# Bilinear interactions of gathered embedding fields feeding a three-layer MLP

A Trainium2 kernel in raw Bass, and a series of changes to it. Each change is traced through the code, then its result is given.

Pool gathers 32 embedding fields into the `rows` ring, the scalar engine doubles each row, and the tensor engine transposes a field into a slot of the PSUM `ring`. Embeddings and pair weights are split into a rounded part, copied by the scalar engine, and a remainder, subtracted by the vector engine, so that each of the 256 blocks is two FP32R matmuls per half batch. The vector engine multiplies each block by `xT` into the `prod` ring, and `sum_group` adds four products at a time into `zacc` through the `pick` matrix. Three dense layers then reuse `ring` and `xT`. Every order between engines is an explicit semaphore count, and the tables `FIELD_USE`, `BLOCK_USE` and `USER` say which use of a `ring` slot must be finished before its next one.

## The inputs

The reference program's inputs, by name, type and shape:

~~~text
dense_ctx: float32 [1024, 16]
ids: int32 [1024, 32]
tbl_0: float32 [125000, 64]
tbl_1: float32 [1000, 64]
tbl_2: float32 [125000, 64]
tbl_3: float32 [12500, 64]
tbl_4: float32 [125000, 64]
tbl_5: float32 [12500, 64]
tbl_6: float32 [1250, 64]
tbl_7: float32 [1000, 64]
tbl_8: float32 [12500, 64]
tbl_9: float32 [1000, 64]
tbl_10: float32 [12500, 64]
tbl_11: float32 [1000, 64]
tbl_12: float32 [12500, 64]
tbl_13: float32 [1250, 64]
tbl_14: float32 [1250, 64]
tbl_15: float32 [12500, 64]
tbl_16: float32 [12500, 64]
tbl_17: float32 [1000, 64]
tbl_18: float32 [12500, 64]
tbl_19: float32 [1250, 64]
tbl_20: float32 [1250, 64]
tbl_21: float32 [1000, 64]
tbl_22: float32 [1250, 64]
tbl_23: float32 [1250, 64]
tbl_24: float32 [1250, 64]
tbl_25: float32 [1250, 64]
tbl_26: float32 [1000, 64]
tbl_27: float32 [1000, 64]
tbl_28: float32 [1000, 64]
tbl_29: float32 [1000, 64]
tbl_30: float32 [1000, 64]
tbl_31: float32 [1000, 64]
W_top1: float32 [512, 512]
b_top1: float32 [512]
W_top2: float32 [512, 256]
b_top2: float32 [256]
W_top3: float32 [256, 1]
L0_rec_W: float32 [496, 64, 64]
~~~

## The kernel

This version passes the check below.

~~~python
import concourse.bass as bass
from concourse import mybir
from contextlib import ExitStack
FP32 = mybir.dt.float32
INT32 = mybir.dt.int32
ALU = mybir.AluOpType
ACT = mybir.ActivationFunctionType
FP32R = mybir.dt.float32r
BATCH, FIELDS, DIM, DENSE = 1024, 32, 64, 16
PAIRS = FIELDS * (FIELDS - 1) // 2
HID1, HID2 = 512, 256
PART = 128
HALF = 512
HALVES = BATCH // HALF
TILES = BATCH // PART
LEVELS = FIELDS // 2
KT = 4
O1, O2 = HID1 // PART, HID2 // PART
TURNS = [[(i, m) for m in range((i + 1) // 2, LEVELS)] for i in reversed(range(FIELDS))]
FIRST = [sum(len(t) for t in TURNS[:n]) for n in range(FIELDS + 1)]
BLOCKS = [b for t in TURNS for b in t]
NB = len(BLOCKS)
GROUP = 4
GROUPS = NB // GROUP
GROUPS_PER_KT = GROUPS // KT
CHUNK = 4
LAG = 3
AHEAD = 4
LRING, PRING, ROWRING, XRING, RAWRING = 3, 8, 4, 3, 2
def pair_row(i, j):
    return i * (2 * FIELDS - i - 1) // 2 + j - i - 1
def chunks(n):
    return (len(TURNS[n]) + CHUNK - 1) // CHUNK
def weights_chunk(n, c, size=CHUNK):
    first = DIM * (n % 2) if c == 0 else PART * size * c
    return slice(first, PART * min(len(TURNS[n]), size * (c + 1)))
CHUNKS_BEFORE = [sum(chunks(k) for k in range(n)) for n in range(FIELDS + 1)]
def group_after(b):
    done = b - LAG
    return done // GROUP if done >= 0 and done % GROUP == GROUP - 1 else None
def prepared_after(n):
    late = max(0, len(TURNS[n]) - AHEAD)
    return max([k for k in range(late + 1) if group_after(FIRST[n] + k) is not None][-1:] or [late])
PREPARED_AFTER = [None] + [prepared_after(n) for n in range(1, FIELDS - 1)] + [None]
def ring_uses():
    u, of_field, of_block = 2, [0, 1], []
    for n, turn in enumerate(TURNS):
        for k in range(len(turn)):
            of_block.append(u)
            u += 1
            if k == PREPARED_AFTER[n]:
                of_field.append(u)
                u += 1
    return of_field, of_block, u
FIELD_USE, BLOCK_USE, TOP_USE = ring_uses()
USER = {**{u: ("field", n) for n, u in enumerate(FIELD_USE)}, **{u: ("block", b) for b, u in enumerate(BLOCK_USE)}}
def groups_left():
    return [g for g in range(GROUPS) if GROUP * g + GROUP - 1 + LAG >= NB]
def place(b):
    g = b // GROUP
    return g // GROUPS_PER_KT, 32 * (b % GROUP) + 2 * (g % GROUPS_PER_KT)
def top1_runs(n):
    runs = {}
    for b in range(FIRST[n], FIRST[n + 1]):
        i, m = BLOCKS[b]
        part, at = place(b)
        for two in range(2):
            if 2 * m + two > i:
                runs.setdefault((part, b % GROUP, two), []).append((at + two, pair_row(i, 2 * m + two)))
    return [(part, *rows[0], len(rows)) for (part, _, _), rows in runs.items()]
def build(nc, dense_ctx, ids, tables, W_top1, b_top1, W_top2, b_top2, W_top3, W, y):
    ctx = ExitStack()
    with ctx:
        def sb(name, shape, dt=FP32):
            return ctx.enter_context(nc.sbuf_tensor(name, shape, dt))
        def sem(name):
            return ctx.enter_context(nc.semaphore(name))
        ids_sb = sb("ids_sb", [PART, TILES, FIELDS], INT32)
        dense_sb = sb("dense_sb", [PART, TILES, DENSE])
        rows = sb("rows", [PART, ROWRING, TILES, 2, DIM])
        xT = sb("xT", [PART, LEVELS, BATCH])
        xsplit = sb("xsplit", [PART, XRING, 2, BATCH], FP32R)
        wraw = sb("wraw", [PART, RAWRING, LEVELS * PART])
        wsplit = sb("wsplit", [PART, 2, LEVELS * PART], FP32R)
        prod = sb("prod", [PART, PRING, BATCH])
        w1 = sb("w1", [PART, KT, HID1])
        w1d = sb("w1d", [DENSE, HID1])
        w2 = sb("w2", [PART, O1, HID2])
        w3 = sb("w3", [PART, O2])
        b1 = sb("b1", [PART, O1])
        b2 = sb("b2", [PART, O2])
        zT = sb("zT", [PART, KT, BATCH])
        denseT = sb("denseT", [DENSE, BATCH])
        ident = sb("ident", [PART, PART])
        pick = sb("pick", [PART, 62])
        h1T, h2T = xT[:, 0:O1, :], xT[:, O1:O1 + O2, :]
        ysb = xT[0:1, O1 + O2, :]
        ring = ctx.enter_context(nc.psum_tensor("ring", [PART, LRING, HALVES, HALF], FP32))
        zacc = ctx.enter_context(nc.psum_tensor("zacc", [PART, HALVES, HALF], FP32))
        ids_in = sem("ids_in")
        dense_in = sem("dense_in")
        consts_in = sem("consts_in")
        w1_in = sem("w1_in")
        w1_zeroed = sem("w1_zeroed")
        pads_zeroed = sem("pads_zeroed")
        w_in = [sem(f"w_in{r}") for r in range(RAWRING)]
        w_high = sem("w_high")
        w_low = sem("w_low")
        rows_in = [sem(f"rows_in{r}") for r in range(ROWRING)]
        ident_zeroed = sem("ident_zeroed")
        ident_made = sem("ident_made")
        pick_zeroed = sem("pick_zeroed")
        pick_made = sem("pick_made")
        rows_twice = sem("rows_twice")
        x_transposed = sem("x_transposed")
        x_high = sem("x_high")
        x_low = sem("x_low")
        x_ready = sem("x_ready")
        dense_transposed = sem("dense_transposed")
        dense_ready = sem("dense_ready")
        left_ready = sem("left_ready")
        prod_ready = sem("prod_ready")
        groups_summed = sem("groups_summed")
        z_ready = sem("z_ready")
        h1_summed = sem("h1_summed")
        h1_ready = sem("h1_ready")
        h2_summed = sem("h2_summed")
        h2_ready = sem("h2_ready")
        y_summed = sem("y_summed")
        y_ready = sem("y_ready")
        y_out = sem("y_out")
        W1_DMAS = sum(len(top1_runs(n)) for n in range(FIELDS))
        block = ctx.enter_context(nc.Block())
        @block.sync
        def _(sp):
            sp.dma_start(ids_sb[:, :, :], ids.rearrange("(t p) f -> p t f", p=PART)).then_inc(ids_in, 16)
            for n in range(1, FIELDS):
                i = FIELDS - 1 - n
                at = DIM * (1 - i % 2)
                old = n - RAWRING
                if old >= 1:
                    sp.wait_ge(w_low, CHUNKS_BEFORE[old + 1])
                for two in range(2):
                    sp.dma_start(
                        wraw[DIM * two:DIM * two + DIM, n % RAWRING, at:at + n * DIM].rearrange("d (p e) -> d p e", e=DIM),
                        W[pair_row(i, i + 1):pair_row(i, i + 1) + n, :, :].rearrange("p d e -> d p e"),
                    ).then_inc(w_in[n % RAWRING], 16)
                if n == 1:
                    sp.dma_start(dense_sb[:, :, :], dense_ctx.rearrange("(t p) k -> p t k", p=PART)).then_inc(dense_in, 16)
                    sp.wait_ge(w1_zeroed, 1)
                for part, partition, row, count in top1_runs(n):
                    sp.dma_start(w1[partition:partition + 2 * (count - 1) + 1:2, part, :],
                                 W_top1[row:row + 2 * GROUP * (count - 1) + 1:2 * GROUP, :]).then_inc(w1_in, 16)
            sp.dma_start(w1d[:, :], W_top1[PAIRS:PAIRS + DENSE, :]).then_inc(consts_in, 16)
            sp.dma_start(w2[:, :, :], W_top2.rearrange("(k p) n -> p k n", p=PART)).then_inc(consts_in, 16)
            sp.dma_start(w3[:, :], W_top3.rearrange("(k p) n -> p (k n)", p=PART),
                         allow_slow_non_contiguous=True).then_inc(consts_in, 16)
            sp.dma_start(b1[:, :], b_top1.rearrange("(k p) -> p k", p=PART),
                         allow_slow_non_contiguous=True).then_inc(consts_in, 16)
            sp.dma_start(b2[:, :], b_top2.rearrange("(k p) -> p k", p=PART),
                         allow_slow_non_contiguous=True).then_inc(consts_in, 16)
            sp.wait_ge(y_ready, 1)
            sp.dma_start(y.rearrange("b n -> n b"), ysb).then_inc(y_out, 16)
            sp.wait_ge(y_out, 16)
        @block.gpsimd
        def _(pool):
            nc.gpsimd.memset(ident[:, :], 0.0).then_inc(ident_zeroed, 1)
            pool.wait_ge(ident_zeroed, 1)
            nc.gpsimd.affine_select(out=ident[:, :], in_=ident[:, :], compare_op=ALU.not_equal, fill=1.0,
                                    base=0, pattern=[[-1, PART]], channel_multiplier=1).then_inc(ident_made, 1)
            pool.wait_ge(ids_in, 16)
            for n in range(FIELDS):
                f = FIELDS - 1 - n
                if n >= ROWRING:
                    pool.wait_ge(x_transposed, n - ROWRING + 1)
                for t in range(TILES):
                    nc.gpsimd.indirect_dma_start(
                        rows[:, n % ROWRING, t, 0, :], None, tables[f][:, :],
                        bass.IndirectOffsetOnAxis(ap=ids_sb[:, t, f:f + 1], axis=0),
                    ).then_inc(rows_in[n % ROWRING], 16)
        @block.tensor
        def _(pe):
            def wait_ring(u):
                if u < LRING:
                    return
                kind, k = USER[u - LRING]
                if kind == "block":
                    pe.wait_ge(prod_ready, k + 1)
                else:
                    pe.wait_ge(x_low, k + 1)
                    pe.wait_ge(x_ready, k + 1)
            def transpose_field(n):
                u = FIELD_USE[n]
                pe.wait_ge(rows_twice, n + 1)
                wait_ring(u)
                for t in range(TILES):
                    at = PART * (t % (TILES // HALVES))
                    last = nc.tensor.transpose(ring[:, u % LRING, t // (TILES // HALVES), at:at + PART],
                                               rows[:, n % ROWRING, t, :, :].rearrange("p a d -> p (a d)"), ident[:, :])
                last.then_inc(x_transposed, 1)
            def sum_group(g):
                part, k = g // GROUPS_PER_KT, g % GROUPS_PER_KT
                pe.wait_ge(prod_ready, GROUP * g + GROUP)
                if k == 0 and part > 0:
                    pe.wait_ge(z_ready, part)
                for h in range(HALVES):
                    for q in range(GROUP):
                        last = nc.tensor.matmul(zacc[32 * q:32 * q + 32, h, :], pick[:, 30 - 2 * k:62 - 2 * k],
                                                prod[:, (GROUP * g + q) % PRING, HALF * h:HALF * h + HALF],
                                                start=(k == 0), stop=(k == GROUPS_PER_KT - 1), skip_group_check=True)
                last.then_inc(groups_summed, 1)
            pe.wait_ge(ident_made, 1)
            pe.wait_ge(dense_in, 16)
            for t in range(TILES):
                at = PART * (t % (TILES // HALVES))
                last = nc.tensor.transpose(zacc[0:DENSE, t // (TILES // HALVES), at:at + PART], dense_sb[:, t, :], ident[:, :])
            last.then_inc(dense_transposed, 1)
            transpose_field(0)
            transpose_field(1)
            pe.wait_ge(dense_ready, 1)
            pe.wait_ge(pads_zeroed, 1)
            pe.wait_ge(pick_made, 2)
            for n, turn in enumerate(TURNS):
                if turn:
                    pe.wait_ge(x_low, n + 1)
                for k in range(len(turn)):
                    b = FIRST[n] + k
                    u = BLOCK_USE[b]
                    if k % CHUNK == 0:
                        pe.wait_ge(w_low, CHUNKS_BEFORE[n] + k // CHUNK + 1)
                    wait_ring(u)
                    for part in range(2):
                        for h in range(HALVES):
                            last = nc.tensor.matmul(ring[:, u % LRING, h, :], wsplit[:, n % 2, PART * k:PART * k + PART],
                                                    xsplit[:, n % XRING, 1 - part, HALF * h:HALF * h + HALF],
                                                    start=(part == 0), stop=(part == 1))
                    last.then_inc(left_ready, 1)
                    if k == PREPARED_AFTER[n]:
                        transpose_field(n + 1)
                    g = group_after(b)
                    if g is not None:
                        sum_group(g)
            for g in groups_left():
                sum_group(g)
            pe.wait_ge(prod_ready, NB)
            pe.wait_ge(w1_in, 16 * W1_DMAS)
            pe.wait_ge(consts_in, 16 * 5)
            for o in range(O1):
                cols = slice(PART * o, PART * o + PART)
                if o >= LRING:
                    pe.wait_ge(h1_ready, o - LRING + 1)
                for h in range(HALVES):
                    at = slice(HALF * h, HALF * h + HALF)
                    nc.tensor.matmul(ring[:, o % LRING, h, :], w1d[:, cols], denseT[:, at], start=True, stop=False)
                    for k in range(KT):
                        if o == 0 and h == 0:
                            pe.wait_ge(z_ready, k + 1)
                        last = nc.tensor.matmul(ring[:, o % LRING, h, :], w1[:, k, cols], zT[:, k, at],
                                                start=False, stop=(k == KT - 1))
                last.then_inc(h1_summed, 1)
            for o in range(O2):
                for h in range(HALVES):
                    for k in range(O1):
                        if o == 0 and h == 0:
                            pe.wait_ge(h1_ready, max(k, 1) + 1)
                        last = nc.tensor.matmul(ring[:, (O1 + o) % LRING, h, :], w2[:, k, PART * o:PART * o + PART],
                                                h1T[:, k, HALF * h:HALF * h + HALF], start=(k == 0), stop=(k == O1 - 1))
                last.then_inc(h2_summed, 1)
            for k in range(O2):
                pe.wait_ge(h2_ready, k + 1)
                for h in range(HALVES):
                    last = nc.tensor.matmul(ring[0:1, (O1 + O2) % LRING, h, :], w3[:, k:k + 1],
                                            h2T[:, k, HALF * h:HALF * h + HALF], start=(k == 0), stop=(k == O2 - 1))
            last.then_inc(y_summed, 1)
        @block.vector
        def _(dve):
            nc.vector.memset(pick[:, :], 0.0).then_inc(pick_zeroed, 1)
            nc.vector.memset(wsplit[:, 1, 0:DIM].bitcast(FP32), 0.0).then_inc(pads_zeroed, 1)
            nc.vector.memset(w1[:, :, :], 0.0).then_inc(w1_zeroed, 1)
            dve.wait_ge(pick_zeroed, 1)
            nc.vector.memset(pick[0:DIM, 30:31], 1.0).then_inc(pick_made, 1)
            nc.vector.memset(pick[DIM:PART, 31:32], 1.0).then_inc(pick_made, 1)
            def weights_low(n, c):
                dve.wait_ge(w_high, n)
                cols = weights_chunk(n, c)
                nc.vector.tensor_tensor(wsplit[DIM:PART, n % 2, cols], wraw[DIM:PART, n % RAWRING, cols],
                                        wsplit[DIM:PART, n % 2, cols].bitcast(FP32), ALU.subtract).then_inc(w_low, 1)
            def field_low(n):
                dve.wait_ge(x_high, n + 1)
                dve.wait_ge(x_ready, n + 1)
                u = FIELD_USE[n]
                nc.vector.tensor_tensor(xsplit[:, n % XRING, 1, :], ring[:, u % LRING, :, :].rearrange("p h c -> p (h c)"),
                                        xsplit[:, n % XRING, 0, :].bitcast(FP32), ALU.subtract).then_inc(x_low, 1)
            weights_low(1, 0)
            field_low(0)
            field_low(1)
            for n, turn in enumerate(TURNS):
                for k, (i, m) in enumerate(turn):
                    b = FIRST[n] + k
                    u = BLOCK_USE[b]
                    dve.wait_ge(left_ready, b + 1)
                    if k == 0:
                        dve.wait_ge(x_ready, n + 1)
                    if b >= PRING:
                        dve.wait_ge(groups_summed, (b - PRING) // GROUP + 1)
                    nc.vector.tensor_tensor(prod[:, b % PRING, :], ring[:, u % LRING, :, :].rearrange("p h c -> p (h c)"),
                                            xT[:, m, :], ALU.mult).then_inc(prod_ready, 1)
                    if n + 1 < FIELDS:
                        for c in range(chunks(n + 1)):
                            if k == min(CHUNK * c, len(turn) - 1):
                                weights_low(n + 1, c)
                    if k == PREPARED_AFTER[n]:
                        field_low(n + 1)
        @block.scalar
        def _(act):
            def copy_rows(n):
                act.wait_ge(rows_in[n % ROWRING], 16 * TILES * (n // ROWRING + 1))
                nc.scalar.copy(rows[:, n % ROWRING, :, 1, :], rows[:, n % ROWRING, :, 0, :]).then_inc(rows_twice, 1)
            def copy_field(n):
                u = FIELD_USE[n]
                act.wait_ge(x_transposed, n + 1)
                if n >= XRING:
                    act.wait_ge(left_ready, FIRST[n - XRING + 1])
                flat = ring[:, u % LRING, :, :].rearrange("p h c -> p (h c)")
                nc.scalar.copy(xsplit[:, n % XRING, 0, :], flat).then_inc(x_high, 1)
                f = FIELDS - 1 - n
                half = slice(DIM * (f % 2), DIM * (f % 2) + DIM)
                nc.scalar.copy(xT[half, f // 2, :], flat[half, :]).then_inc(x_ready, 1)
            def weights_high(n):
                i = FIELDS - 1 - n
                act.wait_ge(w_in[n % RAWRING], 32 * ((n - 1) // RAWRING + 1))
                if n > 2:
                    act.wait_ge(left_ready, FIRST[n - 1])
                cols = slice(DIM * (1 - i % 2), PART * len(TURNS[n]))
                nc.scalar.copy(wsplit[:, n % 2, cols], wraw[:, n % RAWRING, cols]).then_inc(w_high, 1)
            def copy_part(g):
                part = g // GROUPS_PER_KT
                act.wait_ge(groups_summed, g + 1)
                nc.scalar.copy(zT[:, part, :], zacc[:, :, :].rearrange("p h c -> p (h c)")).then_inc(z_ready, 1)
            weights_high(1)
            act.wait_ge(dense_transposed, 1)
            nc.scalar.copy(denseT[:, :], zacc[0:DENSE, :, :].rearrange("p h c -> p (h c)")).then_inc(dense_ready, 1)
            copy_rows(0)
            copy_field(0)
            copy_rows(1)
            copy_field(1)
            for n, turn in enumerate(TURNS):
                if turn and n + 1 < FIELDS:
                    weights_high(n + 1)
                    copy_rows(n + 1)
                for k in range(len(turn)):
                    if k == PREPARED_AFTER[n]:
                        copy_field(n + 1)
                    g = group_after(FIRST[n] + k)
                    if g is not None and g % GROUPS_PER_KT == GROUPS_PER_KT - 1:
                        copy_part(g)
            copy_part(GROUPS - 1)
            act.wait_ge(consts_in, 16 * 5)
            for o in range(O1):
                act.wait_ge(h1_summed, o + 1)
                nc.scalar.activation(h1T[:, o, :], ring[:, o % LRING, :, :].rearrange("p h c -> p (h c)"), ACT.Relu,
                                     bias=b1[:, o:o + 1]).then_inc(h1_ready, 1)
            for o in range(O2):
                act.wait_ge(h2_summed, o + 1)
                nc.scalar.activation(h2T[:, o, :], ring[:, (O1 + o) % LRING, :, :].rearrange("p h c -> p (h c)"), ACT.Relu,
                                     bias=b2[:, o:o + 1]).then_inc(h2_ready, 1)
            act.wait_ge(y_summed, 1)
            nc.scalar.copy(ysb, ring[0:1, (O1 + O2) % LRING, :, :].rearrange("p h c -> p (h c)")).then_inc(y_ready, 1)
TABLES = [f"tbl_{f}" for f in range(FIELDS)]
INPUTS = ["dense_ctx", "ids", *TABLES, "W_top1", "b_top1", "W_top2", "b_top2", "W_top3", "L0_rec_W"]
def kernel(**inputs):
    import numpy as np
    import concourse.bacc as bacc
    from concourse.bass_utils import run_bass_kernel_spmd
    nc = bacc.Bacc("TRN2", target_bir_lowering=False, num_devices=1)
    arrays, aps = {}, {}
    for name in INPUTS:
        a = np.ascontiguousarray(inputs[name])
        arrays[f"in_{name}"] = a
        aps[name] = nc.dram_tensor(f"in_{name}", a.shape, mybir.dt.from_np(a.dtype), kind="ExternalInput").ap()
    y = nc.dram_tensor("out_y", (BATCH, 1), FP32, kind="ExternalOutput").ap()
    build(nc, aps["dense_ctx"], aps["ids"], [aps[t] for t in TABLES], aps["W_top1"], aps["b_top1"],
          aps["W_top2"], aps["b_top2"], aps["W_top3"], aps["L0_rec_W"], y)
    r = run_bass_kernel_spmd(nc, [arrays], core_ids=[0])
    return r.results[0]["out_y"]
~~~

## The check

Each version is built for the chip and then run in the instruction-level simulator with its race detector on. The run must end, and the outputs must be finite and agree with the reference within bounds. A version can fail by a data race (a PSUM bank conflict among them), a semaphore race, a deadlock, NaN or inf, wrong values, a read of memory that it has not written, or a refusal by the build. The simulator fills memory that was never written with NaN and refuses most reads of bytes that still belong to an earlier tile.

## Change 1, to the kernel above

~~~diff
--- before.py
+++ after.py
@@ -25,6 +25,7 @@
 GROUPS_PER_KT = GROUPS // KT
 CHUNK = 4
 LAG = 3
+POOL_FROM = 24
 AHEAD = 4
 LRING, PRING, ROWRING, XRING, RAWRING = 3, 8, 4, 3, 2
 def pair_row(i, j):
@@ -106,6 +107,7 @@
         w_in = [sem(f"w_in{r}") for r in range(RAWRING)]
         w_high = sem("w_high")
         w_low = sem("w_low")
+        w_low_pool = sem("w_low_pool")
         rows_in = [sem(f"rows_in{r}") for r in range(ROWRING)]
         ident_zeroed = sem("ident_zeroed")
         ident_made = sem("ident_made")
@@ -138,7 +140,9 @@
                 i = FIELDS - 1 - n
                 at = DIM * (1 - i % 2)
                 old = n - RAWRING
-                if old >= 1:
+                if old >= POOL_FROM:
+                    sp.wait_ge(w_low_pool, old - POOL_FROM + 1)
+                elif old >= 1:
                     sp.wait_ge(w_low, CHUNKS_BEFORE[old + 1])
                 for two in range(2):
                     sp.dma_start(
@@ -169,8 +173,19 @@
             nc.gpsimd.affine_select(out=ident[:, :], in_=ident[:, :], compare_op=ALU.not_equal, fill=1.0,
                                     base=0, pattern=[[-1, PART]], channel_multiplier=1).then_inc(ident_made, 1)
             pool.wait_ge(ids_in, 16)
+            def weights_low(n):
+                pool.wait_ge(w_high, n)
+                cols = weights_chunk(n, 0, LEVELS)
+                nc.gpsimd.tensor_tensor(wsplit[DIM:PART, n % 2, cols], wraw[DIM:PART, n % RAWRING, cols],
+                                        wsplit[DIM:PART, n % 2, cols].bitcast(FP32), ALU.subtract).then_inc(w_low_pool, 1)
+            def gathered(n):
+                pool.wait_ge(rows_in[n % ROWRING], 16 * TILES * (n // ROWRING + 1))
             for n in range(FIELDS):
                 f = FIELDS - 1 - n
+                if n - ROWRING >= POOL_FROM:
+                    gathered(n - 1)
+                    weights_low(n - ROWRING)
+                    pool.wait_ge(w_low_pool, n - ROWRING - POOL_FROM + 1)
                 if n >= ROWRING:
                     pool.wait_ge(x_transposed, n - ROWRING + 1)
                 for t in range(TILES):
@@ -178,6 +193,9 @@
                         rows[:, n % ROWRING, t, 0, :], None, tables[f][:, :],
                         bass.IndirectOffsetOnAxis(ap=ids_sb[:, t, f:f + 1], axis=0),
                     ).then_inc(rows_in[n % ROWRING], 16)
+            gathered(FIELDS - 1)
+            for n in range(FIELDS - ROWRING, FIELDS):
+                weights_low(n)
         @block.tensor
         def _(pe):
             def wait_ring(u):
@@ -226,7 +244,9 @@
                 for k in range(len(turn)):
                     b = FIRST[n] + k
                     u = BLOCK_USE[b]
-                    if k % CHUNK == 0:
+                    if n >= POOL_FROM and k == 0:
+                        pe.wait_ge(w_low_pool, n - POOL_FROM + 1)
+                    if n < POOL_FROM and k % CHUNK == 0:
                         pe.wait_ge(w_low, CHUNKS_BEFORE[n] + k // CHUNK + 1)
                     wait_ring(u)
                     for part in range(2):
@@ -305,7 +325,7 @@
                         dve.wait_ge(groups_summed, (b - PRING) // GROUP + 1)
                     nc.vector.tensor_tensor(prod[:, b % PRING, :], ring[:, u % LRING, :, :].rearrange("p h c -> p (h c)"),
                                             xT[:, m, :], ALU.mult).then_inc(prod_ready, 1)
-                    if n + 1 < FIELDS:
+                    if n + 1 < POOL_FROM:
                         for c in range(chunks(n + 1)):
                             if k == min(CHUNK * c, len(turn) - 1):
                                 weights_low(n + 1, c)
~~~

For fields from `POOL_FROM` = 24 on, the change moves the `wsplit` subtraction from the vector engine to Pool, counted by `w_low_pool` and interleaved with the gathers. Two things are to be checked: whether each `w_low_pool` wait in the tensor and sync blocks counts the field whose `wsplit` or `wraw` it guards, and whether no Pool wait in `gathered` or `weights_low` depends on work queued behind it.

`w_low_pool` rises once per field, 24 to 31, and `weights_chunk(n, 0, LEVELS)` spans a whole field. The tensor block waits for `n - POOL_FROM + 1`: 1 for field 24, 8 for field 31. Refilling `wraw` for field 26, the sync block has `old` = 24 and waits for 1; for field 25 it has `old` = 23 and waits for `w_low` at `CHUNKS_BEFORE[24]`, which the vector engine still reaches. Each wait counts the field it guards.

In iteration 28 `gathered(27)` waits for gathers already issued. `weights_low(24)` needs `w_high` at 24, raised at the start of turn 23. `weights_low` in iteration n needs the start of turn n - 5, hence gathers up to field n - 5 and any Pool remainders up to field n - 6, all queued earlier. The last four calls follow all gathers, and `weights_high(f)` needs blocks through turn f - 2, transposes through field f - 1 and remainders through f - 2, which stand ahead on Pool.

Each Q7 core takes its instructions in order, so `gathered` shows that earlier gathers have left the cores, and the wait on `w_low_pool` holds the next gathers until the subtraction is complete.

Verdict: it passes the check.

Result: the version passed the check.

## Change 2, to the kernel above

~~~diff
--- before.py
+++ after.py
@@ -24,9 +24,9 @@
 GROUPS = NB // GROUP
 GROUPS_PER_KT = GROUPS // KT
 CHUNK = 4
-LAG = 3
+LAG = 2
 AHEAD = 4
-LRING, PRING, ROWRING, XRING, RAWRING = 3, 8, 4, 3, 2
+LRING, PRING, ROWRING, XRING, RAWRING = 3, 5, 5, 3, 3
 def pair_row(i, j):
     return i * (2 * FIELDS - i - 1) // 2 + j - i - 1
 def chunks(n):
@@ -137,9 +137,8 @@
             for n in range(1, FIELDS):
                 i = FIELDS - 1 - n
                 at = DIM * (1 - i % 2)
-                old = n - RAWRING
-                if old >= 1:
-                    sp.wait_ge(w_low, CHUNKS_BEFORE[old + 1])
+                if n - RAWRING >= 1:
+                    sp.wait_ge(w_low, CHUNKS_BEFORE[n - RAWRING + 1])
                 for two in range(2):
                     sp.dma_start(
                         wraw[DIM * two:DIM * two + DIM, n % RAWRING, at:at + n * DIM].rearrange("d (p e) -> d p e", e=DIM),
@@ -282,7 +281,9 @@
             nc.vector.memset(pick[DIM:PART, 31:32], 1.0).then_inc(pick_made, 1)
             def weights_low(n, c):
                 dve.wait_ge(w_high, n)
-                cols = weights_chunk(n, c)
+                i = FIELDS - 1 - n
+                first = DIM * (1 - i % 2) if c == 0 else PART * CHUNK * c
+                cols = slice(first, PART * min(len(TURNS[n]), CHUNK * (c + 1)))
                 nc.vector.tensor_tensor(wsplit[DIM:PART, n % 2, cols], wraw[DIM:PART, n % RAWRING, cols],
                                         wsplit[DIM:PART, n % 2, cols].bitcast(FP32), ALU.subtract).then_inc(w_low, 1)
             def field_low(n):
~~~

The change sets `LAG` to 2, resizes the `prod`, `rows` and `wraw` rings to 5, 5 and 3 slots, and writes two expressions inline. Two things are to be checked: whether the product that reuses a `prod` slot waits only for a `groups_summed` count the tensor engine can reach without that product, and whether the `w_in` and `w_low` waits count the right use of each of three `wraw` slots.

Product b overwrites product b - 5 and waits for `(b - PRING) // GROUP + 1` groups; for b = 4g + 5 that includes group g. With `LAG` = 2 the tensor engine calls `sum_group(g)` after block 4g + 5, and the call waits for `prod_ready` at 4g + 4, which means products up to 4g + 3. Block 4g + 5, and a transpose directly after it, wait for `ring` uses three back, all earlier than that block. Their products and `field_low` calls stand before product 4g + 5 on the vector engine, so the count is reached without that product.

Field n adds 32 to `w_in[n % RAWRING]`. `32 * ((n - 1) // RAWRING + 1)` is 32 for fields 1 to 3 and 64 for fields 4 to 6, the first and second use of each slot. A refill for field n waits for `CHUNKS_BEFORE[n - RAWRING + 1]`, every chunk through field n - 3, and `weights_low` itself follows `w_high`, so both readers of the slot are done. The rings still take 65,536 bytes per partition, and `DIM * (1 - i % 2)` equals `DIM * (n % 2)` because i + n = 31.

Verdict: it passes the check.

Result: the version passed the check.

## Change 3, on top of change 2

~~~diff
--- before.py
+++ after.py
@@ -24,36 +24,31 @@
 GROUPS = NB // GROUP
 GROUPS_PER_KT = GROUPS // KT
 CHUNK = 4
-LAG = 2
+LAG = 3
 AHEAD = 4
-LRING, PRING, ROWRING, XRING, RAWRING = 3, 5, 5, 3, 3
+LRING, PRING, ROWRING, XRING, RAWRING = 3, 8, 4, 3, 2
 def pair_row(i, j):
     return i * (2 * FIELDS - i - 1) // 2 + j - i - 1
 def chunks(n):
     return (len(TURNS[n]) + CHUNK - 1) // CHUNK
-def weights_chunk(n, c, size=CHUNK):
-    first = DIM * (n % 2) if c == 0 else PART * size * c
-    return slice(first, PART * min(len(TURNS[n]), size * (c + 1)))
 CHUNKS_BEFORE = [sum(chunks(k) for k in range(n)) for n in range(FIELDS + 1)]
-def group_after(b):
-    done = b - LAG
-    return done // GROUP if done >= 0 and done % GROUP == GROUP - 1 else None
-def prepared_after(n):
-    late = max(0, len(TURNS[n]) - AHEAD)
-    return max([k for k in range(late + 1) if group_after(FIRST[n] + k) is not None][-1:] or [late])
-PREPARED_AFTER = [None] + [prepared_after(n) for n in range(1, FIELDS - 1)] + [None]
+def prepares_after(n, k):
+    return n + 1 < FIELDS and k == max(0, len(TURNS[n]) - AHEAD)
 def ring_uses():
     u, of_field, of_block = 2, [0, 1], []
     for n, turn in enumerate(TURNS):
         for k in range(len(turn)):
             of_block.append(u)
             u += 1
-            if k == PREPARED_AFTER[n]:
+            if prepares_after(n, k) and n + 1 > 1:
                 of_field.append(u)
                 u += 1
     return of_field, of_block, u
 FIELD_USE, BLOCK_USE, TOP_USE = ring_uses()
 USER = {**{u: ("field", n) for n, u in enumerate(FIELD_USE)}, **{u: ("block", b) for b, u in enumerate(BLOCK_USE)}}
+def group_after(b):
+    done = b - LAG
+    return done // GROUP if done >= 0 and done % GROUP == GROUP - 1 else None
 def groups_left():
     return [g for g in range(GROUPS) if GROUP * g + GROUP - 1 + LAG >= NB]
 def place(b):
@@ -234,7 +229,7 @@
                                                     xsplit[:, n % XRING, 1 - part, HALF * h:HALF * h + HALF],
                                                     start=(part == 0), stop=(part == 1))
                     last.then_inc(left_ready, 1)
-                    if k == PREPARED_AFTER[n]:
+                    if prepares_after(n, k) and n + 1 > 1:
                         transpose_field(n + 1)
                     g = group_after(b)
                     if g is not None:
@@ -310,7 +305,7 @@
                         for c in range(chunks(n + 1)):
                             if k == min(CHUNK * c, len(turn) - 1):
                                 weights_low(n + 1, c)
-                    if k == PREPARED_AFTER[n]:
+                    if n + 1 < FIELDS and n + 1 > 1 and k == min(max(0, len(turn) - AHEAD) + 1, len(turn) - 1):
                         field_low(n + 1)
         @block.scalar
         def _(act):
@@ -329,7 +324,7 @@
                 nc.scalar.copy(xT[half, f // 2, :], flat[half, :]).then_inc(x_ready, 1)
             def weights_high(n):
                 i = FIELDS - 1 - n
-                act.wait_ge(w_in[n % RAWRING], 32 * ((n - 1) // RAWRING + 1))
+                act.wait_ge(w_in[n % RAWRING], 32 * ((n - 1) // RAWRING + 1 if n % RAWRING else n // RAWRING))
                 if n > 2:
                     act.wait_ge(left_ready, FIRST[n - 1])
                 cols = slice(DIM * (1 - i % 2), PART * len(TURNS[n]))
@@ -350,7 +345,7 @@
                     weights_high(n + 1)
                     copy_rows(n + 1)
                 for k in range(len(turn)):
-                    if k == PREPARED_AFTER[n]:
+                    if prepares_after(n, k) and n + 1 > 1:
                         copy_field(n + 1)
                     g = group_after(FIRST[n] + k)
                     if g is not None and g % GROUPS_PER_KT == GROUPS_PER_KT - 1:
~~~

The change restores the earlier `LAG` and ring sizes, places each field's transpose by `prepares_after` instead of `PREPARED_AFTER`, and runs `field_low` up to one block after that transpose. Two things are to be checked: whether `FIELD_USE` and `BLOCK_USE` follow the order in which the tensor engine fills `ring`, and whether every `x_low` wait can be met with `field_low` at its new position among the products.

`ring_uses` gives uses 0 and 1 to fields 0 and 1, then walks the blocks and adds a field use where `prepares_after(n, k) and n + 1 > 1` holds. The tensor block issues `transpose_field(0)` and `transpose_field(1)`, then each block, then a transpose under the same test. Turns 1 to 30 each contain k = `max(0, len(TURNS[n]) - AHEAD)` once, which gives fields 2 to 31 one use each. The tables follow the fill order.

Let block k = late be use u. The field is use u + 1, and blocks late + 1, late + 2 and late + 3 are uses u + 2 to u + 4. `wait_ring` asks for the field's `x_low` first at u + 4. `field_low` follows product late + 1, whose block is already issued. With fewer than four blocks, the next turn's wait on `x_low` comes after every block of this one, and `field_low` follows a product of this turn.

Product b waits for group `(b - PRING) // GROUP`, summed after a block no later than b - 2, from products no later than b - 5. Nothing there waits for a `field_low` that stands behind product b, so each `x_low` count is met.

Verdict: it passes the check.

Result: the version passed the check.

## Change 4, on top of change 3

~~~diff
--- before.py
+++ after.py
@@ -24,9 +24,9 @@
 GROUPS = NB // GROUP
 GROUPS_PER_KT = GROUPS // KT
 CHUNK = 4
-LAG = 3
+LAG = 2
 AHEAD = 4
-LRING, PRING, ROWRING, XRING, RAWRING = 3, 8, 4, 3, 2
+LRING, PRING, ROWRING, XRING, RAWRING = 3, 5, 5, 3, 3
 def pair_row(i, j):
     return i * (2 * FIELDS - i - 1) // 2 + j - i - 1
 def chunks(n):
@@ -169,7 +169,7 @@
                     pool.wait_ge(x_transposed, n - ROWRING + 1)
                 for t in range(TILES):
                     nc.gpsimd.indirect_dma_start(
-                        rows[:, n % ROWRING, t, 0, :], None, tables[f][:, :],
+                        rows[:, n % ROWRING, t, :], None, tables[f][:, :],
                         bass.IndirectOffsetOnAxis(ap=ids_sb[:, t, f:f + 1], axis=0),
                     ).then_inc(rows_in[n % ROWRING], 16)
         @block.tensor
~~~

The change sets `LAG` to 2, resizes the `prod`, `rows` and `wraw` rings to 5, 5 and 3 slots, and drops one index from the gather's destination. Two things are to be checked: whether `rows[:, n % ROWRING, t, :]` has the extent of one table row under the declared shape of `rows`, and whether `groups_summed` frees each of five `prod` slots without a circular wait.

`rows` is declared `[PART, ROWRING, TILES, 2, DIM]`. The new destination `rows[:, n % ROWRING, t, :]` fixes the ring slot and the tile and leaves 128 partitions, two copies and 64 elements. A row of `tables[f]` supplies one copy, 64 elements, because the second copy is written by `copy_rows`. The destination is the side of the gather without indices, and that side may be only the partitions and one contiguous run. Here it has a partition dimension and two free dimensions, (64, 2) and (1, 64), which the slice leaves unmerged, and holds 128 elements per partition, twice a table row. The dropped `0` was what left a single free dimension.

For `prod`, product 4g + 5 waits for group g. `sum_group(g)` follows block 4g + 5 and needs products only up to 4g + 3. A transpose after that block waits for `ring` uses before it, and `field_low`, at most one product after the transpose's block, is first needed three blocks after that block or, in a shorter turn, at the start of the next turn. No circle forms over the five slots.

Construction therefore stops at Pool's first `indirect_dma_start`, before any engine runs.

Verdict: the build refuses it.

Result: the version was refused by the build.

~~~text
AssertionError: indirect_dma_start: the out AP [[5120, 128], [64, 2], [1, 64]] is on the non-indexed side and has 3 dims, but the non-indexed side may have at most two, [partitions, one contiguous run]. For a deeper pattern TRN2 leaves rows unwritten or writes the wrong cells. Merge the free dims (for example `t[:].rearrange("p a b -> p (a b)")`), drop a size-1 dim, or issue one indirect DMA per run.
  line 378, in kernel: build(nc, aps["dense_ctx"], aps["ids"], [aps[t] for t in TABLES], aps["W_top1"], aps["b_top1"],
  line 159, in build: @block.gpsimd
  line 171, in _: nc.gpsimd.indirect_dma_start(
~~~

## Change 5, on top of change 3

~~~diff
--- before.py
+++ after.py
@@ -24,9 +24,9 @@
 GROUPS = NB // GROUP
 GROUPS_PER_KT = GROUPS // KT
 CHUNK = 4
-LAG = 3
+LAG = 2
 AHEAD = 4
-LRING, PRING, ROWRING, XRING, RAWRING = 3, 8, 4, 3, 2
+LRING, PRING, ROWRING, XRING, RAWRING = 3, 5, 5, 3, 3
 def pair_row(i, j):
     return i * (2 * FIELDS - i - 1) // 2 + j - i - 1
 def chunks(n):
@@ -185,7 +185,7 @@
                     pe.wait_ge(x_ready, k + 1)
             def transpose_field(n):
                 u = FIELD_USE[n]
-                pe.wait_ge(rows_twice, n + 1)
+                pe.wait_ge(rows_in[n % ROWRING], 16 * TILES * (n // ROWRING + 1))
                 wait_ring(u)
                 for t in range(TILES):
                     at = PART * (t % (TILES // HALVES))
~~~

The change sets `LAG` to 2, resizes the `prod`, `rows` and `wraw` rings, and makes `transpose_field` wait on `rows_in` instead of `rows_twice`. Two things are to be checked: whether both halves of the `rows` slot are written before the transpose reads them, and whether a gather that waits on `x_transposed` refills a `rows` slot only after `copy_rows` has finished with it.

A `rows` slot has two halves per tile. The gathers write half 0 and raise `rows_in`; `copy_rows` on the scalar engine waits for that same count, copies half 0 into half 1 and raises `rows_twice`. `transpose_field` reads `rows[:, n % ROWRING, t, :, :]`, all 128 columns. With the new line, `transpose_field(0)` waits for `rows_in[0]` at 128, which is the very count that lets `copy_rows(0)` begin. No line orders the copy before the transpose. The tensor engine reads columns 64 to 127 of slot 0 while they have never been written, and the transpose turns them into partitions 64 to 127 of `ring`: 64 × 128 NaN values for a tile.

Refills show a second fault. The gather of field n waits for `x_transposed` at n - 4, which used to imply `rows_twice`. Now the transpose may finish before `copy_rows(n - 5)` has read half 0, and the gather may overwrite it. The first refill belongs to field 5, so the unwritten half of field 0 is met first.

NaN enters `ring` with the first transposed field.

Verdict: it produces NaN or inf.

Result: the version produced NaN or inf.

~~~text
NonfiniteError: ring has 8192 nan elements, 6.25%
~~~

## Change 6, on top of change 1

~~~diff
--- before.py
+++ after.py
@@ -25,7 +25,7 @@
 GROUPS_PER_KT = GROUPS // KT
 CHUNK = 4
 LAG = 3
-POOL_FROM = 24
+POOL_FROM = 18
 AHEAD = 4
 LRING, PRING, ROWRING, XRING, RAWRING = 3, 8, 4, 3, 2
 def pair_row(i, j):
@@ -178,14 +178,10 @@
                 cols = weights_chunk(n, 0, LEVELS)
                 nc.gpsimd.tensor_tensor(wsplit[DIM:PART, n % 2, cols], wraw[DIM:PART, n % RAWRING, cols],
                                         wsplit[DIM:PART, n % 2, cols].bitcast(FP32), ALU.subtract).then_inc(w_low_pool, 1)
-            def gathered(n):
-                pool.wait_ge(rows_in[n % ROWRING], 16 * TILES * (n // ROWRING + 1))
             for n in range(FIELDS):
                 f = FIELDS - 1 - n
                 if n - ROWRING >= POOL_FROM:
-                    gathered(n - 1)
                     weights_low(n - ROWRING)
-                    pool.wait_ge(w_low_pool, n - ROWRING - POOL_FROM + 1)
                 if n >= ROWRING:
                     pool.wait_ge(x_transposed, n - ROWRING + 1)
                 for t in range(TILES):
@@ -193,7 +189,6 @@
                         rows[:, n % ROWRING, t, 0, :], None, tables[f][:, :],
                         bass.IndirectOffsetOnAxis(ap=ids_sb[:, t, f:f + 1], axis=0),
                     ).then_inc(rows_in[n % ROWRING], 16)
-            gathered(FIELDS - 1)
             for n in range(FIELDS - ROWRING, FIELDS):
                 weights_low(n)
         @block.tensor
~~~

The change lowers `POOL_FROM` to 18 and removes `gathered` and Pool's own wait on `w_low_pool`, so gathers and subtractions follow each other without those waits. Two things are to be checked: whether every consumer of `rows`, `wsplit` and `wraw` is ordered by its own wait on `rows_in` or `w_low_pool`, and whether Pool's queue order lets fields 18 onward proceed without a circular wait.

The tensor engine reads `rows` after `rows_twice`, which follows `rows_in`; it reads `wsplit` after `w_low_pool` at `n - POOL_FROM + 1`; the sync block refills `wraw` after `w_low_pool` at `old - POOL_FROM + 1`. Those consumers are ordered. In iteration n, `weights_low(n - 4)` needs `w_high` from turn n - 5, hence gathers up to field n - 5, which are queued earlier. There is no circular wait.

What decides is Pool against itself. In iteration 22 Pool has issued the gathers of fields 0 to 21. Its last wait, `x_transposed` at 18, and `w_high` at 18 show only fields up to 17 as gathered. `weights_low(18)` is issued with the gathers of fields 18 to 21 still unordered. The Trainium skill, "GPSIMD Engine Reference", says consecutive Pool instructions are no barrier between Q7 cores. A gather reads its index column on 128 partitions, with 64-79 on core 4; the subtraction starts at partition `DIM`, so core 0 reads 64-79.

Two cores can then read the same sixteen partitions at once, a hazard on the chip. The removed wait after the subtraction opens the same hazard towards field 22's gathers, issued later.

Verdict: it fails with a data race.

Result: the version failed with a data race.

~~~text
RaceCondition: Serialization hazard (Pool instruction with Q7 core 4 reading SBUF partitions 64-79 then Pool instruction with Q7 core 0 reading SBUF partitions 64-79): the earlier instruction completes at semaphore $111 >= 768 and engine Pool has only waited for $111 >= 640 when the current instruction issues; two Q7 cores both reading, or both writing, the same 16 SBUF partitions at the same time can corrupt data and hang the Pool engine (seen on trn2 hardware). Make the Pool engine wait for the earlier instruction's completion before it issues the current one.
Earlier instruction:
[cut]
~~~

## Change 7, on top of change 3

~~~diff
--- before.py
+++ after.py
@@ -24,9 +24,9 @@
 GROUPS = NB // GROUP
 GROUPS_PER_KT = GROUPS // KT
 CHUNK = 4
-LAG = 3
+LAG = 2
 AHEAD = 4
-LRING, PRING, ROWRING, XRING, RAWRING = 3, 8, 4, 3, 2
+LRING, PRING, ROWRING, XRING, RAWRING = 3, 5, 5, 3, 3
 def pair_row(i, j):
     return i * (2 * FIELDS - i - 1) // 2 + j - i - 1
 def chunks(n):
@@ -283,7 +283,6 @@
                                         wsplit[DIM:PART, n % 2, cols].bitcast(FP32), ALU.subtract).then_inc(w_low, 1)
             def field_low(n):
                 dve.wait_ge(x_high, n + 1)
-                dve.wait_ge(x_ready, n + 1)
                 u = FIELD_USE[n]
                 nc.vector.tensor_tensor(xsplit[:, n % XRING, 1, :], ring[:, u % LRING, :, :].rearrange("p h c -> p (h c)"),
                                         xsplit[:, n % XRING, 0, :].bitcast(FP32), ALU.subtract).then_inc(x_low, 1)
~~~

The change sets `LAG` to 2, resizes the `prod`, `rows` and `wraw` rings, and removes the `x_ready` wait from `field_low`. Two things are to be checked: whether every later reader of `xT` and every reuse of the `ring` slot still waits for the second copy in `copy_field`, and whether `field_low` and that copy may access the same `ring` slot without an order between them.

`copy_field` issues two scalar copies out of one `ring` slot: the first fills `xsplit` and raises `x_high`, the second fills half of `xT` and raises `x_ready`. The products of turn n wait for `x_ready` at n + 1 when k is 0, and `wait_ring` asks for both `x_low` and `x_ready` before the slot is filled again. Readers of `xT` and later uses of the slot stay ordered after the second copy.

`field_low(0)` now waits only for `x_high` at 1. That count comes from the first copy; the scalar engine's next instruction is the second. For field 0, f is 31, so `half` is partitions 64 to 127, and the second copy reads `flat[half, :]` over both banks of slot 0. The vector engine's subtraction reads the same two banks on partitions 0 to 127, with nothing between them.

The Trainium skill, "PSUM — Partial Sum Buffer", states that two engines on one bank and 32-partition quadrant at the same time collide, reads against reads included, and that colliding reads return wrong data. The bank is unguarded from the first field onward, and a run on the chip can go wrong too.

Verdict: it fails with a data race.

Result: the version failed with a data race.

~~~text
PsumBankConflict: PSUM bank conflict (core 0): DVE READ(ring) and the earlier Activation READ(ring) both use PSUM bank 0, partitions 64-95, and nothing orders them: the earlier instruction is Activation instruction #5 and engine DVE is only synchronized with Activation instructions through #4. Two engines may not access one 2048-byte PSUM bank within the same 32-partition quadrant at the same time, reads included and whether or not their bytes overlap (here partitions 64-127 on Activation and 0-127 on DVE): the bank is one single-ported RAM per partition and the hardware does not arbitrate. On trn2 the NEFF runs to completion and NRT reports TRAINIUM_NC_ERROR_TYPE_PSUM_COLLISION (NRT_EXEC_COMPLETED_WITH_ERR, code 1004), a colliding read can return corrupted data and a colliding Activation or DVE write is mostly dropped; measured for every pairing of a PE write, an Activation read or write and a DVE read or write in one block, clean across quadrants and across banks. Order the two with a semaphore wait, or put them on different banks. (neuron-cc's scheduler fences such pairs, in a pass concourse does not run; Tile serializes the accesses to each PSUM bank.)
[cut]
~~~

## Change 8, on top of change 3

~~~diff
--- before.py
+++ after.py
@@ -24,9 +24,9 @@
 GROUPS = NB // GROUP
 GROUPS_PER_KT = GROUPS // KT
 CHUNK = 4
-LAG = 3
+LAG = 2
 AHEAD = 4
-LRING, PRING, ROWRING, XRING, RAWRING = 3, 8, 4, 3, 2
+LRING, PRING, ROWRING, XRING, RAWRING = 3, 5, 6, 3, 3
 def pair_row(i, j):
     return i * (2 * FIELDS - i - 1) // 2 + j - i - 1
 def chunks(n):
@@ -169,7 +169,7 @@
                     pool.wait_ge(x_transposed, n - ROWRING + 1)
                 for t in range(TILES):
                     nc.gpsimd.indirect_dma_start(
-                        rows[:, n % ROWRING, t, 0, :], None, tables[f][:, :],
+                        rows[:, n % ROWRING, t, :], None, tables[f][:, :],
                         bass.IndirectOffsetOnAxis(ap=ids_sb[:, t, f:f + 1], axis=0),
                     ).then_inc(rows_in[n % ROWRING], 16)
         @block.tensor
@@ -189,8 +189,8 @@
                 wait_ring(u)
                 for t in range(TILES):
                     at = PART * (t % (TILES // HALVES))
-                    last = nc.tensor.transpose(ring[:, u % LRING, t // (TILES // HALVES), at:at + PART],
-                                               rows[:, n % ROWRING, t, :, :].rearrange("p a d -> p (a d)"), ident[:, :])
+                    twice = rows[:, n % ROWRING, t, :].unsqueeze(1).broadcast_to([PART, 2, DIM])
+                    last = nc.tensor.transpose(ring[:, u % LRING, t // (TILES // HALVES), at:at + PART], twice, ident[:, :])
                 last.then_inc(x_transposed, 1)
             def sum_group(g):
                 part, k = g // GROUPS_PER_KT, g % GROUPS_PER_KT
~~~

The change sets `LAG` to 2, resizes the rings with `ROWRING` 6, drops an index from the gather's destination, and transposes a broadcast view of `rows`. Two things are to be checked: whether the gather and `broadcast_to([PART, 2, DIM])` receive slices of the rank and extent they need from `rows` as declared, and whether all SBUF buffers fit at the new ring sizes.

`rows` keeps the shape `[PART, ROWRING, TILES, 2, DIM]`, so `rows[:, n % ROWRING, t, :]` is 128 × 2 × 64. As the gather's destination it has two free dimensions where one run is allowed, and `unsqueeze(1)` makes it 128 × 1 × 2 × 64, four dimensions against the three of `broadcast_to([PART, 2, DIM])`. Both uses are faults, but they stand inside engine blocks, and those are traced only after every `sb` call has been made.

Bytes per partition, in order of allocation: `ids_sb` 1,024, `dense_sb` 512, `rows` 6 × 4,096 = 24,576, `xT` 65,536, `xsplit` 24,576, `wraw` 3 × 8,192 = 24,576, `wsplit` 16,384, `prod` 5 × 4,096 = 20,480, `w1` 8,192, `w1d` 2,048, `w2` 4,096, `w3`, `b1` and `b2` 32, `zT` 16,384, `denseT` 4,096. The sum is 212,512. The Trainium skill, "SBUF — State Buffer", gives 224 KiB less 16 KiB of descriptor scratch, about 208 KiB.

`ident` needs 512 more, which makes 213,024. The allocation of `ident` does not fit, and the build stops there.

Verdict: the build refuses it.

Result: the version was refused by the build.

~~~text
AssertionError: ran out of SBUF while allocating tensor ident (dt.float32[128, 128]); need 512B, have 256B (base=229088, top=229344)
  line 378, in kernel: build(nc, aps["dense_ctx"], aps["ids"], [aps[t] for t in TABLES], aps["W_top1"], aps["b_top1"],
  line 89, in build: ident = sb("ident", [PART, PART])
  line 70, in sb: return ctx.enter_context(nc.sbuf_tensor(name, shape, dt))
~~~

## Change 9, on top of change 3

~~~diff
--- before.py
+++ after.py
@@ -24,9 +24,9 @@
 GROUPS = NB // GROUP
 GROUPS_PER_KT = GROUPS // KT
 CHUNK = 4
-LAG = 3
+LAG = 2
 AHEAD = 4
-LRING, PRING, ROWRING, XRING, RAWRING = 3, 8, 4, 3, 2
+LRING, PRING, ROWRING, XRING, RAWRING = 3, 5, 6, 3, 3
 def pair_row(i, j):
     return i * (2 * FIELDS - i - 1) // 2 + j - i - 1
 def chunks(n):
@@ -72,7 +72,7 @@
             return ctx.enter_context(nc.semaphore(name))
         ids_sb = sb("ids_sb", [PART, TILES, FIELDS], INT32)
         dense_sb = sb("dense_sb", [PART, TILES, DENSE])
-        rows = sb("rows", [PART, ROWRING, TILES, 2, DIM])
+        rows = sb("rows", [PART, ROWRING, TILES, DIM])
         xT = sb("xT", [PART, LEVELS, BATCH])
         xsplit = sb("xsplit", [PART, XRING, 2, BATCH], FP32R)
         wraw = sb("wraw", [PART, RAWRING, LEVELS * PART])
@@ -106,7 +106,6 @@
         ident_made = sem("ident_made")
         pick_zeroed = sem("pick_zeroed")
         pick_made = sem("pick_made")
-        rows_twice = sem("rows_twice")
         x_transposed = sem("x_transposed")
         x_high = sem("x_high")
         x_low = sem("x_low")
@@ -169,7 +168,7 @@
                     pool.wait_ge(x_transposed, n - ROWRING + 1)
                 for t in range(TILES):
                     nc.gpsimd.indirect_dma_start(
-                        rows[:, n % ROWRING, t, 0, :], None, tables[f][:, :],
+                        rows[:, n % ROWRING, t, :], None, tables[f][:, :],
                         bass.IndirectOffsetOnAxis(ap=ids_sb[:, t, f:f + 1], axis=0),
                     ).then_inc(rows_in[n % ROWRING], 16)
         @block.tensor
@@ -185,12 +184,12 @@
                     pe.wait_ge(x_ready, k + 1)
             def transpose_field(n):
                 u = FIELD_USE[n]
-                pe.wait_ge(rows_twice, n + 1)
+                pe.wait_ge(rows_in[n % ROWRING], 16 * TILES * (n // ROWRING + 1))
                 wait_ring(u)
                 for t in range(TILES):
                     at = PART * (t % (TILES // HALVES))
-                    last = nc.tensor.transpose(ring[:, u % LRING, t // (TILES // HALVES), at:at + PART],
-                                               rows[:, n % ROWRING, t, :, :].rearrange("p a d -> p (a d)"), ident[:, :])
+                    twice = rows[:, n % ROWRING, t, :].unsqueeze(1).broadcast_to([PART, 2, DIM])
+                    last = nc.tensor.transpose(ring[:, u % LRING, t // (TILES // HALVES), at:at + PART], twice, ident[:, :])
                 last.then_inc(x_transposed, 1)
             def sum_group(g):
                 part, k = g // GROUPS_PER_KT, g % GROUPS_PER_KT
@@ -283,7 +282,6 @@
                                         wsplit[DIM:PART, n % 2, cols].bitcast(FP32), ALU.subtract).then_inc(w_low, 1)
             def field_low(n):
                 dve.wait_ge(x_high, n + 1)
-                dve.wait_ge(x_ready, n + 1)
                 u = FIELD_USE[n]
                 nc.vector.tensor_tensor(xsplit[:, n % XRING, 1, :], ring[:, u % LRING, :, :].rearrange("p h c -> p (h c)"),
                                         xsplit[:, n % XRING, 0, :].bitcast(FP32), ALU.subtract).then_inc(x_low, 1)
@@ -309,9 +307,6 @@
                         field_low(n + 1)
         @block.scalar
         def _(act):
-            def copy_rows(n):
-                act.wait_ge(rows_in[n % ROWRING], 16 * TILES * (n // ROWRING + 1))
-                nc.scalar.copy(rows[:, n % ROWRING, :, 1, :], rows[:, n % ROWRING, :, 0, :]).then_inc(rows_twice, 1)
             def copy_field(n):
                 u = FIELD_USE[n]
                 act.wait_ge(x_transposed, n + 1)
@@ -336,14 +331,11 @@
             weights_high(1)
             act.wait_ge(dense_transposed, 1)
             nc.scalar.copy(denseT[:, :], zacc[0:DENSE, :, :].rearrange("p h c -> p (h c)")).then_inc(dense_ready, 1)
-            copy_rows(0)
             copy_field(0)
-            copy_rows(1)
             copy_field(1)
             for n, turn in enumerate(TURNS):
                 if turn and n + 1 < FIELDS:
                     weights_high(n + 1)
-                    copy_rows(n + 1)
                 for k in range(len(turn)):
                     if prepares_after(n, k) and n + 1 > 1:
                         copy_field(n + 1)
~~~

The change removes the second copy in `rows`, `copy_rows` and `rows_twice`, transposes a broadcast view, drops the `x_ready` wait in `field_low`, and resizes `LAG` and the rings. Two things are to be checked: whether the `rows_in` wait and broadcast view give `transpose_field` each row twice, fully gathered, and whether readers of `xT` and reuses of `ring` are ordered after `copy_field` without that `x_ready` wait.

`rows` now holds one copy per tile, so the gather's destination is 128 × 64, a single run. `rows_in[n % ROWRING]` at `16 * TILES * (n // ROWRING + 1)` counts all eight gathers of field n, so the rows are complete. `twice` is that slice with an inserted dimension: 128 partitions, then step 0 count 2, then step 1 count 64. A transpose is a matmul `in.T @ identity`, so `twice` is the stationary operand, which must be a K × M pattern with exactly one free dimension. A step of 0 followed by 64 steps of 1 cannot merge into one run of 128. The earlier `rearrange("p a d -> p (a d)")` could, since both copies lay side by side. The build refuses `transpose_field(0)`.

Readers of `xT` still wait for `x_ready` when k is 0, and `wait_ring` still asks for it before a `ring` slot is refilled. `field_low`, however, now reads the `ring` banks after `x_high` alone, while the second copy of `copy_field` reads them: a PSUM collision, and a second fault.

That fault needs the kernel to run, so the refused operand is met first.

Verdict: the build refuses it.

Result: the version was refused by the build.

~~~text
AssertionError: matmul: the stationary operand (lhsT) lowers to [[3072, 128], [0, 2], [1, 64]], which must be a [K, M] pattern with exactly one free dimension (got 3 dims including the partition dim); slice or rearrange lhsT so its free dims merge (the compiler back end: "RHS AP can only have one free dimension")
  line 370, in kernel: build(nc, aps["dense_ctx"], aps["ids"], [aps[t] for t in TABLES], aps["W_top1"], aps["b_top1"],
  line 174, in build: @block.tensor
  line 211, in _: transpose_field(0)
  line 192, in transpose_field: last = nc.tensor.transpose(ring[:, u % LRING, t // (TILES // HALVES), at:at + PART], twice, ident[:, :])
~~~

## Change 10, on top of change 1

~~~diff
--- before.py
+++ after.py
@@ -185,7 +185,6 @@
                 if n - ROWRING >= POOL_FROM:
                     gathered(n - 1)
                     weights_low(n - ROWRING)
-                    pool.wait_ge(w_low_pool, n - ROWRING - POOL_FROM + 1)
                 if n >= ROWRING:
                     pool.wait_ge(x_transposed, n - ROWRING + 1)
                 for t in range(TILES):
~~~

The change removes Pool's wait on `w_low_pool` after each `weights_low` inside the gather loop, so the next gathers may issue while the subtraction runs. Two things are to be checked: whether the gathers into `rows` touch nothing that the running subtraction reads or writes, and whether the tensor block's reads of `wsplit` and the sync block's refills of `wraw` wait on `w_low_pool` themselves.

A gather writes `rows` and reads `ids_sb` on 128 partitions. The subtraction reads `wraw` and `wsplit` and writes `wsplit`, on partitions 64 to 127. No byte is shared, but the partitions are. In iteration 28 Pool issues `weights_low(24)` and then waits only for `x_transposed` at 25. Field 24 is transposed in turn 23, before the tensor engine asks for `w_low_pool` at 1 in turn 24, so that count says nothing about the subtraction.

The Trainium skill, "GPSIMD Engine Reference", says a core starts its next Pool instruction once its own share is finished. The subtraction starts at partition `DIM`, so core 0 reads partitions 64-79. Core 4, which serves 64-79 of a 128-partition gather, has no part in it and can read the index column for field 28 meanwhile. Two cores reading the same sixteen partitions at once is a hazard on the chip.

The tensor block waits for `n - POOL_FROM + 1` before reading `wsplit`, and the sync block for `old - POOL_FROM + 1` before refilling `wraw`. Both stay ordered. The conflict lies inside Pool, between the first subtraction and the gathers after it.

Verdict: it fails with a data race.

Result: the version failed with a data race.

~~~text
RaceCondition: Serialization hazard (Pool instruction with Q7 core 0 reading SBUF partitions 64-79 then Pool instruction with Q7 core 4 reading SBUF partitions 64-79): the earlier instruction is Pool instruction #232 and engine Pool is only synchronized with Pool instructions through #7 when the current instruction issues; two Q7 cores both reading, or both writing, the same 16 SBUF partitions at the same time can corrupt data and hang the Pool engine (seen on trn2 hardware). Make the Pool engine wait for the earlier instruction's completion before it issues the current one.
Earlier instruction:
[cut]
~~~
